# A change to a kernel

A Trainium2 kernel in Tile for eight cores. Each change is traced through the code before it is run; then its result is given, and at the end why.

## The reference

~~~python
import numpy as np
import jax
import jax.numpy as jnp
def _softmax(x, axis=-1):
    return jax.nn.softmax(x, axis=axis)
def _gelu(x):
    return jax.nn.gelu(x, approximate=True)
def _silu(x):
    return jax.nn.silu(x)
def _sigmoid(x):
    return jax.nn.sigmoid(x)
def _layernorm(x, axis=-1, eps=1e-05):
    m = jnp.mean(x, axis=axis, keepdims=True)
    v = jnp.var(x, axis=axis, keepdims=True)
    return (x - m) / jnp.sqrt(v + eps)
def _scatter_add(tgt, idx, src, axis=0):
    return tgt.at[idx].add(src)
def _segment_sum(src, seg, n):
    return jax.ops.segment_sum(src, seg, n)
kernel_name = 'mk_adaln_d1_jaxref_r8_0d29f3'
def setup_float32(seed: int=0):
    np.random.seed(seed)
    _w = jnp.asarray
    def _L0_attn_setup():
        import jax, jax.numpy as jnp
        import numpy as np
        EPS = 1.1920929e-07
        def _rms(x):
            return x * jax.lax.rsqrt(jnp.mean(x * x, axis=-1, keepdims=True) + EPS)
        key = jax.random.key(0)
        k0, k1, k2, k3 = jax.random.split(key, 4)
        B, S, D, DFF = (4, 256, 256, 1024)
        x = jax.random.normal(k0, (B, S, D), dtype=jnp.float32)
        w_qkv = jax.random.normal(k1, (3 * D, D), dtype=jnp.float32) * 0.02
        w_swiglu = jax.random.normal(k2, (2 * DFF, D), dtype=jnp.float32) * 0.02
        w_out = jax.random.normal(k3, (D, DFF), dtype=jnp.float32) * 0.02
        return {'x': x, 'w_qkv': w_qkv, 'w_swiglu': w_swiglu, 'w_out': w_out}
    _L0_attn_in = _L0_attn_setup()
    def _L0_ffn_setup():
        import jax, jax.numpy as jnp
        import numpy as np
        DIM_IN = 256
        DIM_HIDDEN = 1024
        key = jax.random.key(0)
        k_x, k_g, k_u, k_d = jax.random.split(key, 4)
        s_in = 1.0 / np.sqrt(DIM_IN)
        s_hid = 1.0 / np.sqrt(DIM_HIDDEN)
        x = jax.random.normal(k_x, (4, 256, DIM_IN), dtype=jnp.float32)
        w_gate = jax.random.uniform(k_g, (DIM_HIDDEN, DIM_IN), jnp.float32, -s_in, s_in)
        w_up = jax.random.uniform(k_u, (DIM_HIDDEN, DIM_IN), jnp.float32, -s_in, s_in)
        w_down = jax.random.uniform(k_d, (DIM_IN, DIM_HIDDEN), jnp.float32, -s_hid, s_hid)
        return {'x': x, 'w_gate': w_gate, 'w_up': w_up, 'w_down': w_down}
    _L0_ffn_in = _L0_ffn_setup()
    _L0_c = _w((lambda *s: np.random.randn(*s).astype(np.float32) * 0.05)(1, 256))
    _L0_wmod = _w((lambda *s: np.random.randn(*s).astype(np.float32) * 0.05)(256, 6 * 256) * 256 ** (-0.5))
    _d = {'L0_attn_x': _L0_attn_in['x'], 'L0_attn_w_qkv': _L0_attn_in['w_qkv'], 'L0_attn_w_swiglu': _L0_attn_in['w_swiglu'], 'L0_attn_w_out': _L0_attn_in['w_out'], 'L0_ffn_w_gate': _L0_ffn_in['w_gate'], 'L0_ffn_w_up': _L0_ffn_in['w_up'], 'L0_ffn_w_down': _L0_ffn_in['w_down'], 'L0_c': _L0_c, 'L0_wmod': _L0_wmod}
    _x0 = _d['L0_attn_x']
    _d['L0_attn_x'] = jax.random.normal(jax.random.fold_in(jax.random.key(0), 1), (1, 2048, 256), dtype=_x0.dtype)
    del _x0
    return _d
def reference_float32(L0_attn_x, L0_attn_w_qkv, L0_attn_w_swiglu, L0_attn_w_out, L0_ffn_w_gate, L0_ffn_w_up, L0_ffn_w_down, L0_c, L0_wmod):
    def _L0_attn_ref(x, w_qkv, w_swiglu, w_out):
        import jax, jax.numpy as jnp
        import numpy as np
        EPS = 1.1920929e-07
        def _rms(x):
            return x * jax.lax.rsqrt(jnp.mean(x * x, axis=-1, keepdims=True) + EPS)
        qkv = _rms(x) @ w_qkv.T
        q, k, v = jnp.split(qkv, 3, axis=-1)
        q = _rms(q)
        k = _rms(k)
        w = jnp.exp(k)
        kv_cum = jnp.cumsum(w * v, axis=1)
        w_cum = jnp.cumsum(w, axis=1)
        y = jax.nn.sigmoid(q) * (kv_cum / (w_cum + 1e-06))
        uv = y @ w_swiglu.T
        u, g = jnp.split(uv, 2, axis=-1)
        return x + u * jax.nn.silu(g) @ w_out.T
    def _L0_ffn_ref(x, w_gate, w_up, w_down):
        import jax, jax.numpy as jnp
        import numpy as np
        DIM_IN = 256
        DIM_HIDDEN = 1024
        gate = jnp.einsum('bsd,hd->bsh', x, w_gate)
        up = jnp.einsum('bsd,hd->bsh', x, w_up)
        gated = jax.nn.silu(gate) * up
        return jnp.einsum('bsh,dh->bsd', gated, w_down)
    x = L0_attn_x
    mod = (_silu(L0_c) @ L0_wmod).reshape(L0_c.shape[0], 6, 1, -1)
    sa, ca, ga, sb, cb, gb = (mod[:, 0], mod[:, 1], mod[:, 2], mod[:, 3], mod[:, 4], mod[:, 5])
    ga = (2 * (ga >= 0) - 1) * jnp.maximum(jnp.abs(ga), 0.25)
    gb = (2 * (gb >= 0) - 1) * jnp.maximum(jnp.abs(gb), 0.25)
    h = _layernorm(x, axis=-1) * (1 + ca) + sa
    x = x + ga * _L0_attn_ref(h, L0_attn_w_qkv, L0_attn_w_swiglu, L0_attn_w_out)
    h = _layernorm(x, axis=-1) * (1 + cb) + sb
    x = x + gb * _L0_ffn_ref(h, L0_ffn_w_gate, L0_ffn_w_up, L0_ffn_w_down)
    return x
_drawn_inputs = setup_float32
def setup_float32(seed=0):
    import zlib
    import numpy as np
    out = dict(_drawn_inputs(seed))
    spreads = {}
    factors = {'L0_attn_w_qkv': 8.0,
     'L0_attn_w_swiglu': 8.0,
     'L0_attn_w_out': 8.0,
     'L0_ffn_w_gate': 8.0,
     'L0_ffn_w_up': 8.0,
     'L0_ffn_w_down': 8.0}
    for name, (base, spread) in spreads.items():
        noise = np.random.default_rng([zlib.crc32(name.encode()), seed]).standard_normal(out[name].shape)
        drawn = base * np.exp(spread * noise) if base else spread * noise
        out[name] = jnp.asarray(drawn.astype(out[name].dtype))
    for name, factor in factors.items():
        out[name] = (out[name] * factor).astype(out[name].dtype)
    return out
def setup_inputs():
    return {k: jnp.asarray(v).astype(jnp.bfloat16) for k, v in setup_float32(0).items()}
def reference(**inputs):
    out = reference_float32(**{k: v.astype(jnp.float32) for k, v in inputs.items()})
    return jax.tree.map(lambda v: v.astype(jnp.bfloat16), out)
~~~

## The kernel

This version passes the check below.

~~~python
import concourse.bass as bass
from concourse import mybir
from concourse.libnrt import PhysicalAddress, logical_to_physical_core_id
from concourse.kernels.custom_comms.operand import get_peer_info
F32 = mybir.dt.float32
BF = mybir.dt.bfloat16
ALU = mybir.AluOpType
AF = mybir.ActivationFunctionType
ET = mybir.EngineType
CORES = 8
P = 128
D = 256
H = 1024
RMS_EPS = 1.1920929e-07
QK_SCALE = 4096.0
EPS2 = QK_SCALE * QK_SCALE * RMS_EPS
LN_EPS = 1e-05
GROUP = [list(range(CORES))]
ALL = ("core_a", "core_b", "hbm")
PIECES = ((0, 1, 8), (1, 1, 4), (1, 4, 8))
def input_shard_spec():
    return {
        "L0_attn_x": (None, ALL, None),
        "L0_attn_w_swiglu": (ALL, None),
        "L0_attn_w_out": (None, ALL),
        "L0_ffn_w_gate": (ALL, None),
        "L0_ffn_w_up": (ALL, None),
        "L0_ffn_w_down": (None, ALL),
    }
def _to_rank0(arm):
    base = arm.logical - arm.logical % CORES
    at = lambda r: PhysicalAddress.from_phys(
        logical_to_physical_core_id(base + r, arm.node_id_4) % 128, node_id=arm.node_id_4
    )
    return arm.logical % CORES, at
def kernel(tc, ins, outs):
    nc = tc.nc
    pe, act, dve, pool, sp = nc.tensor, nc.scalar, nc.vector, nc.gpsimd, nc.sync
    x_d = ins["L0_attn_x"]
    out = outs[0]
    with (
        tc.sbuf_pool(name="sb", bufs=1) as sb,
        tc.psum_pool(name="ps", bufs=1) as ps,
        tc.manual_schedule(engines={ET.PE, ET.Activation, ET.DVE}),
    ):
        def S(name, shape, dt=F32):
            return sb.tile(shape, dt, name=name)
        def B(i, name, shape, dt=F32):
            return ps.tile(list(shape), dt, name=name, tag=f"b{i}", bufs=1)
        x = S("x", [P, 2, D], BF)
        c_sb = S("c_sb", [P, 2], BF)
        wqkv = S("wqkv", [P, 6, D], BF)
        wqkv_v = ins["L0_attn_w_qkv"].rearrange("(c p) d -> p c d", p=P)
        wmod_v = ins["L0_wmod"].rearrange("(p k) (s c) -> p k s c", k=2, s=6)
        wmod_a = S("wmod_a", [P, 2, 2, D], BF)
        wmod_g = S("wmod_g", [P, 2, 2, D], BF)
        wmod_b = S("wmod_b", [P, 2, 2, D], BF)
        wsw = S("wsw", [P, 2, D], BF)
        wsh = S("wsh", [P, 4, D], BF)
        sp.dma_start(out=x[:], in_=x_d[0].rearrange("(t p) d -> p t d", p=P))
        act.dma_start(out=c_sb[:], in_=ins["L0_c"][0].rearrange("(p k) -> p k", k=2))
        act.preload_act_table_set("natural_log_exp_and_others")
        sp.dma_start(out=wqkv[:, 2:4], in_=wqkv_v[:, 2:4])
        sp.dma_start(out=wmod_a[:], in_=wmod_v[:, :, 0:2])
        sp.dma_start(out=wqkv[:, 4:6], in_=wqkv_v[:, 4:6])
        sp.dma_start(out=wsw[:], in_=ins["L0_attn_w_swiglu"].rearrange("(i p) d -> p i d", p=P))
        sp.dma_start(out=wqkv[:, 0:2], in_=wqkv_v[:, 0:2])
        sp.dma_start(out=wmod_g[:], in_=wmod_v[:, :, 2:6:3])
        sp.dma_start(out=wsh[:, 1, :], in_=ins["L0_ffn_w_gate"][:, :])
        sp.dma_start(out=wsh[:, 2, :], in_=ins["L0_ffn_w_up"][:, :])
        for i, w in ((0, "attn_w_out"), (3, "ffn_w_down")):
            sp.dma_start(
                out=wsh[:, i, :].rearrange("p (k f) -> p k f", k=2),
                in_=ins[f"L0_{w}"].rearrange("(k p) f -> p k f", k=2),
            )
        sp.dma_start(out=wmod_b[:], in_=wmod_v[:, :, 3:5])
        ones = S("ones", [P, P], BF)
        dve.memset(ones[:], 1.0)
        inv128 = S("inv128", [P, 2, P], BF)
        pool.memset(inv128[:], 1.0 / P)
        warm_rhs = S("warm_rhs", [P, 512], BF)
        dve.memset(warm_rhs[:], 0.0)
        ident = S("ident", [P, P], BF)
        pool.affine_select(
            out=ident[:], in_=ones[:], pattern=[[-1, P]], compare_op=ALU.is_equal, fill=0.0, base=0, channel_multiplier=1
        )
        eps_ln = S("eps_ln", [P, 1])
        dve.memset(eps_ln[:], LN_EPS)
        neg_half = S("neg_half", [P, 2])
        pool.memset(neg_half[:], -0.5)
        st2 = [S(f"st2_{t}", [P, 9]) for t in range(2)]
        for t in range(2):
            pool.memset(st2[t][:, 6:8], 0.0)
            pool.memset(st2[t][:, 8:9], D * LN_EPS)
        tri = S("tri", [P, P], BF)
        pool.affine_select(
            out=tri[:], in_=ones[:], pattern=[[1, P]], compare_op=ALU.is_ge, fill=0.0, base=0, channel_multiplier=-1
        )
        plus_a = S("plus_a", [P, 4])
        pool.memset(plus_a[:, 0:2], 0.0)
        pool.memset(plus_a[:, 2:4], 1.0)
        allt = [S(f"allt{i}", [P, CORES, 2]) for i in range(2)]
        ones8 = S("ones8", [P, CORES, CORES])
        pool.memset(ones8[:], 1.0)
        below = S("below", [P, CORES, CORES])
        pool.affine_select(
            out=below[:],
            in_=ones8[:],
            pattern=[[1, CORES], [-1, CORES]],
            compare_op=ALU.is_gt,
            fill=0.0,
            base=0,
            channel_multiplier=0,
        )
        cc_ = S("cc_", [P, 2])
        th = S("th", [P, 2])
        sc1 = S("sc1", [P, 2])
        sc2 = S("sc2", [P, 2])
        sc = S("sc", [P, 2], BF)
        pool.tensor_scalar(cc_[:], c_sb[:], -80.0, None, ALU.max)
        act.activation(th[:], cc_[:], AF.Exp, scale=-1.0)
        pid = pool.partition_id()
        before = S("before", [P, 1, CORES])
        pool.tensor_copy(before[:], below[:, bass.ds(pid, 1), :])
        warm_ps = B(6, "warm_ps", [P, 512])
        def warm(n, cols=512, dst=None):
            for _ in range(n):
                pe.matmul(
                    (warm_ps if dst is None else dst)[:, 0:cols],
                    lhsT=ones[:],
                    rhs=warm_rhs[:, 0:cols],
                    start=True,
                    stop=True,
                )
        def copy(eng, o, i, scale=1.0):
            if eng is dve:
                dve.tensor_copy(o, i)
            else:
                act.activation(o, i, AF.Copy, scale=scale)
        def mod_cols(m, w, sc):
            for i in range(4):
                for k in range(2):
                    pe.matmul(
                        m[:, i : i + 1],
                        lhsT=w[:, k, i // 2, (i % 2) * P : (i % 2 + 1) * P],
                        rhs=sc[:, k : k + 1],
                        start=k == 0,
                        stop=k == 1,
                    )
        warm(6)
        warm(1, 256)
        st = [S(f"st{t}", [P, 6]) for t in range(2)]
        mv = [S(f"mv{t}", [P, 2]) for t in range(2)]
        lnv = [S(f"lnv{t}", [P, 1]) for t in range(2)]
        rstd = [S(f"rstd{t}", [P, 1]) for t in range(2)]
        xn = [S(f"xn{t}", [P, D], BF) for t in range(2)]
        def xnorm(t):
            dve.tensor_scalar(xn[t][:], x[:, t, :], mv[t][:, 0:1], rstd[t][:], ALU.subtract, ALU.mult)
        dve.bn_stats(st[0][:], x[:, 0, :])
        dve.bn_aggr(mv[0][:], st[0][:])
        dve.bn_stats(st[1][:], x[:, 1, :])
        dve.tensor_scalar(sc1[:], th[:], 1.0, None, ALU.add)
        dve.bn_aggr(mv[1][:], st[1][:])
        dve.reciprocal(sc2[:], sc1[:])
        for t in range(2):
            act.activation(lnv[t][:], mv[t][:, 1:2], AF.Ln, bias=eps_ln[:])
            act.activation(rstd[t][:], lnv[t][:], AF.Exp, scale=-0.5)
        xnorm(0)
        dve.tensor_tensor(sc[:], sc2[:], c_sb[:], ALU.mult)
        xnorm(1)
        wqkvT = S("wqkvT", [P, 2, 3 * D], BF)
        def w_T(bank, c0):
            w_ps = B(bank, f"w_ps{c0}", [P, 2, 2, P], BF)
            for k in range(2):
                for c in range(2):
                    pe.transpose(w_ps[:, k, c, :], wqkv[:, c0 + c, k * P : (k + 1) * P], ident[:])
            return w_ps
        def wT_copy(eng, w_ps, c0, scale=1.0):
            copy(
                eng,
                wqkvT[:, :, c0 * P : (c0 + 2) * P],
                w_ps[:].rearrange("p k c m -> p k (c m)"),
                scale,
            )
        wk_ps = w_T(0, 2)
        wT_copy(act, wk_ps, 2, QK_SCALE)
        xT_ps = {(t, j): B(((4, 3), (2, 6))[t][j], f"xT_ps{t}{j}", [P, P], BF) for t in range(2) for j in range(2)}
        m_ps = B(7, "m_ps", [P, 4])
        mod_cols(m_ps, wmod_a, sc)
        for t, j in ((0, 1), (0, 0), (1, 0), (1, 1)):
            pe.transpose(xT_ps[t, j][:], xn[t][:, j * P : (j + 1) * P], ident[:])
        wv_ps = w_T(1, 4)
        mod_a = S("mod_a", [P, 4])
        dve.tensor_tensor(mod_a[:], m_ps[:], plus_a[:], ALU.add)
        hTs = {(t, j): S(f"hT{t}{j}", [P, P], BF) for t in range(2) for j in range(2)}
        hT = lambda t, j: hTs[t, j][:]
        for t, j in ((0, 1), (0, 0), (1, 0), (1, 1)):
            if j:
                act.activation(hT(t, j), xT_ps[t, j][:], AF.Identity, scale=mod_a[:, 3:4], bias=mod_a[:, 1:2])
            else:
                dve.tensor_scalar(hT(t, j), xT_ps[t, j][:], mod_a[:, 2:3], mod_a[:, 0:1], ALU.mult, ALU.add)
        wT_copy(dve, wv_ps, 4)
        sw = [S(f"sw{i}", [P, 2, P], BF) for i in range(2)]
        swall = [S(f"swall{i}", [P, CORES, 2, P], BF) for i in range(2)]
        woall = [S(f"woall{k}", [P, CORES, P], BF) for k in range(2)]
        wall = [S(f"wall{i}", [P, CORES, 2, P], BF) for i in range(3)]
        recv = [S(f"recv{i}", [P, CORES, D], BF) for i in range(2)]
        cc_cm = tc.collective(
            replica_groups=GROUP,
            shared_outs=[allt[0][:], allt[1][:], swall[0][:], swall[1][:], *(w[:] for w in woall), *(w[:] for w in wall), recv[0][:], recv[1][:]],
            sems=9 + len(PIECES),
        )
        cc = cc_cm.__enter__()
        def sw_T(dst, i):
            for k in range(2):
                pe.transpose(dst[:, k, :], wsw[:, i, k * P : (k + 1) * P], ident[:])
        def sw_send(i, ps_):
            copy(dve, sw[i][:].rearrange("p c m -> p (c m)"), ps_.rearrange("p c m -> p (c m)"))
        def sw_broadcast(i):
            return cc.remote_dma_broadcast_einops(
                swall[i][:], sw[i][:], remote_sem=cc.sems[(2, 4)[i]], repeat="R p c f -> S p R c f"
            )
        kk = [B((4, 6)[t], f"kk{t}", [P, D]) for t in range(2)]
        vv = B(3, "vv", [P, 2, D])
        def proj(dst, t, lo):
            for j in range(2):
                pe.matmul(
                    dst,
                    lhsT=hT(t, j),
                    rhs=wqkvT[:, j, lo : lo + D],
                    start=j == 0,
                    stop=j == 1,
                )
        gram = [B((7, 5)[t], f"gram{t}", [P, P]) for t in range(2)]
        for t in range(2):
            proj(kk[t][:], t, D)
            for j in range(2):
                pe.matmul(gram[t][:], lhsT=hT(t, j), rhs=hT(t, j), start=j == 0, stop=j == 1)
        wq_ps = w_T(0, 0)
        sw_ps = B(2, "sw_ps", [P, 2, P], BF)
        sw_T(sw_ps, 0)
        proj(vv[:, 0, :], 0, 2 * D)
        mg_ps = B(5, "mg_ps", [P, 4])
        mod_cols(mg_ps, wmod_g, sc)
        gu_ps = B(7, "gu_ps", [P, 6, P], BF)
        for i in range(2):
            for k in range(2):
                pe.transpose(gu_ps[:, 2 * i + k, :], wsh[:, 1 + i, k * P : (k + 1) * P], ident[:])
        proj(vv[:, 1, :], 1, 2 * D)
        shf = [S(f"shf{i}", [P, 2, P], BF) for i in range(3)]
        inc_w = {}
        def w_broadcast(i):
            inc_w[i] = cc.remote_dma_broadcast_einops(
                wall[i][:], shf[i][:], remote_sem=cc.sems[(1, 6, 7)[i]], repeat="R p c f -> S p R c f"
            )
        msq2 = S("msq2", [P, 2])
        msq = [msq2[:, t : t + 1] for t in range(2)]
        r2 = S("r2", [P, 2])
        r = [r2[:, t : t + 1] for t in range(2)]
        lo_ = [S(f"lo{t}", [P, 1]) for t in range(2)]
        rk = [S(f"rk{t}", [P, 1]) for t in range(2)]
        scr = S("scr", [P, D], BF)
        scr2 = S("scr2", [P, P], BF)
        ss = [S(f"ss{t}", [P, 1]) for t in range(4)]
        for t in range(2):
            act.activation(scr[:], kk[t][:], AF.Square, accum_out=ss[t][:])
        for t in range(2):
            dve.tensor_tensor_reduce(
                out=scr2[:],
                in0=gram[t][:],
                in1=ident[:],
                scale=EPS2 / D,
                scalar=EPS2 * RMS_EPS,
                op0=ALU.mult,
                op1=ALU.add,
                accum_out=msq[t],
            )
            pool.tensor_tensor(r[t], msq[t], neg_half[:, 0:1], ALU.pow)
        def rms_scale(t, dst, ln, ssq):
            return (
                lambda: act.activation(ln[:], ssq[:], AF.Ln, scale=1.0 / D, bias=msq[t]),
                lambda: act.activation(dst[:], ln[:], AF.Exp, scale=-0.5),
            )
        def rms_scales(dst, ln, ssq):
            for step in range(2):
                for t in range(2):
                    rms_scale(t, dst[t], ln[t], ssq[t])[step]()
        rms_scales(rk, lo_, ss[0:2])
        tri_r = [S(f"tri_r{t}", [P, P], BF) for t in range(2)]
        def tri_r_(t):
            dve.tensor_scalar(tri_r[t][:], tri[:], r[t], EPS2**0.5, ALU.mult, ALU.mult)
        dve.tensor_scalar(
            wqkvT[:, :, 0:D].rearrange("p k (c m) -> p k c m", c=2), wq_ps[:], -QK_SCALE, None, ALU.mult
        )
        sw_send(0, sw_ps[:])
        inc_s = sw_broadcast(0)
        mg = S("mg", [P, 4])
        dve.tensor_copy(mg[:], mg_ps[:])
        tri_r_(0)
        def gu_copy(i):
            copy(
                dve,
                shf[i][:].rearrange("p c m -> p (c m)"),
                gu_ps[:, 2 * i : 2 * i + 2].rearrange("p c m -> p (c m)"),
            )
        gu_copy(0)
        tri_r_(1)
        sgn = S("sgn", [P, 4])
        gabs = S("gabs", [P, 4])
        gate = S("gate", [P, 4])
        pool.tensor_scalar(sgn[:], mg[:], 0.0, -0.5, ALU.is_ge, ALU.add)
        pool.tensor_tensor(gabs[:], sgn[:], mg[:], ALU.mult)
        pool.tensor_scalar(gabs[:], gabs[:], 0.125, 4.0, ALU.max, ALU.mult)
        pool.tensor_tensor(gate[:], gabs[:], sgn[:], ALU.mult)
        dg = {0: S("dga", [P, 2, P], BF), 3: S("dgb", [P, 2, P], BF)}
        def diag(i, k):
            pool.tensor_scalar(dg[i][:, k, :], ident[:], gate[:, i // 3 * 2 + k : i // 3 * 2 + k + 1], None, ALU.mult)
        q_ps = [B((1, 2)[t], f"q_ps{t}", [P, D]) for t in range(2)]
        for t in range(2):
            proj(q_ps[t][:], t, 0)
        sw_T(gu_ps[:, 4:6], 1)
        vw = [S(f"vw{t}", [P, 2 * D], BF) for t in range(2)]
        tot = [S(f"tot{i}", [P, 2]) for i in range(2)]
        for t in range(2):
            act.activation(vw[t][:, D : 2 * D], kk[t][:], AF.Exp, scale=rk[t][:])
            dve.tensor_tensor(vw[t][:, 0:D], vv[:, t, :], vw[t][:, D : 2 * D], ALU.mult)
        t_ps = [B((6, 0)[i], "t_ps", [P, 2]) for i in range(2)]
        r_col = lambda t: tri_r[t][:, P - 1 : P]
        cw = B(4, "cw", [P, 2, 2 * P])
        ckv = B(5, "ckv", [P, 2, 2 * P])
        def cumsum(dst, lo, tris, row):
            for j in range(2):
                f = slice(lo + j * P, lo + (j + 1) * P)
                pe.matmul(dst[:, j, 0:P], lhsT=vw[0][:, f], rhs=tris[0], start=True, stop=True)
                pe.matmul(dst[:, j, P : 2 * P], lhsT=vw[0][:, f], rhs=row, start=True, stop=False)
                pe.matmul(dst[:, j, P : 2 * P], lhsT=vw[1][:, f], rhs=tris[1], start=False, stop=True)
        def sums(dst, lo, one_of):
            for j in range(2):
                f = slice(lo + j * P, lo + (j + 1) * P)
                for t in range(2):
                    pe.matmul(t_ps[dst][:, j : j + 1], lhsT=vw[t][:, f], rhs=one_of(t), start=t == 0, stop=t == 1)
        def tot_send(i):
            dve.tensor_copy(tot[i][:], t_ps[i][:])
            return cc.remote_dma_broadcast_einops(
                allt[i][:], tot[i][:], remote_sem=cc.sems[(0, 5)[i]], repeat="R p f -> S p R f"
            )
        sums(1, D, lambda t: ones[:, 0:1])
        inc1 = tot_send(1)
        cumsum(cw, D, (tri[:], tri[:]), ones[:])
        sums(0, 0, r_col)
        cumsum(ckv, 0, (tri_r[0][:], tri_r[1][:]), r_col(0).to_broadcast([P, P]))
        diag(0, 0)
        gu_copy(1)
        sw_send(1, gu_ps[:, 4:6])
        inc = tot_send(0)
        inc_s1 = sw_broadcast(1)
        w_broadcast(0)
        diag(0, 1)
        diag(3, 0)
        diag(3, 1)
        cc.wait_inc(cc.sems[5], inc1, acquire=[allt[1][:]])
        cc.wait_inc(cc.sems[0], inc, acquire=[allt[0][:]])
        cc.wait_inc(cc.sems[2], inc_s, acquire=[swall[0][:]])
        cc.wait_inc(cc.sems[4], inc_s1, acquire=[swall[1][:]])
        e = S("e", [P, 2, D], BF)
        lq = [S(f"lq{t}", [P, 1]) for t in range(2)]
        rq = [S(f"rq{t}", [P, 1]) for t in range(2)]
        ope = {}
        def e_(t, lo, hi):
            act.activation(e[:, t, lo:hi], q_ps[t][:, lo:hi], AF.Exp, scale=rq[t][:])
        def sq(t):
            act.activation(scr[:], q_ps[t][:], AF.Square, accum_out=ss[2 + t][:])
        lr = [rms_scale(t, rq[t], lq[t], ss[2 + t]) for t in range(2)]
        sq(0)
        lr[0][0]()
        sq(1)
        lr[0][1]()
        lr[1][0]()
        e_(0, 0, P)
        lr[1][1]()
        e_(0, P, D)
        e_(1, 0, P)
        e_(1, P, D)
        mb = []
        def one_T(t, j):
            bank = B(((0, 6), (3, 1))[t][j], f"ope{t}{j}", [P, P + 4])
            ope[t, j] = bank[:, 0:P]
            if t == j == 0:
                mb.append(bank[:, P : P + 4])
            pe.matmul(ope[t, j], lhsT=ones[:], rhs=inv128[:, 0], start=True, stop=False, skip_group_check=True)
        def e_T(t, j):
            pe.matmul(ope[t, j], lhsT=e[:, t, j * P : (j + 1) * P], rhs=ident[:], start=False, stop=True, skip_group_check=True)
        cwc = S("cwc", [P, 2, 2 * P])
        sh_ps = None
        def sh_T(i):
            for k in range(2):
                pe.matmul(
                    sh_ps[:, i // 3, k, :],
                    lhsT=wsh[:, i, k * P : (k + 1) * P],
                    rhs=dg[i][:, k, :],
                    start=True,
                    stop=True,
                )
        def sh_copy(dst, i):
            copy(dve, dst[:].rearrange("p c m -> p (c m)"), sh_ps[:, i // 3].rearrange("p c m -> p (c m)"))
        sho = [S(f"sho{k}", [P, P], BF) for k in range(2)]
        one_T(0, 0)
        one_T(0, 1)
        one_T(1, 0)
        e_T(0, 0)
        e_T(0, 1)
        copy(dve, cwc[:].rearrange("p j t -> p (j t)"), cw[:].rearrange("p j t -> p (j t)"))
        mod_b = S("mod_b", [P, 4])
        den = S("den", [P, 2, 2 * P])
        lden = S("lden", [P, 2, 2 * P])
        rden = S("rden", [P, 2, 2 * P])
        yT = S("yT", [P, 2, 2 * P], BF)
        carry = [S(f"carry{i}", [P, 1]) for i in range(4)]
        parts = S("parts", [P, 4, CORES])
        def carries(i):
            dve.tensor_tensor_reduce(
                out=parts[:, i, :],
                in0=allt[i // 2][:, :, i % 2],
                in1=before[:, 0, :],
                scale=1.0,
                scalar=1e-06 if i >= 2 else 0.0,
                op0=ALU.mult,
                op1=ALU.add,
                accum_out=carry[i][:],
            )
        carries(2)
        carries(3)
        o = {}
        def attn_x(t):
            o[t] = B((6, 7)[t], f"o{t}", [P, D])
            pe.matmul(o[t][:], lhsT=ident[:], rhs=x[:, t, :], start=True, stop=False)
        def attn_h(t):
            for j in range(2):
                pe.matmul(
                    o[t][:, j * P : (j + 1) * P],
                    lhsT=hT(t, j),
                    rhs=dg[0][:, j, :],
                    start=False,
                    stop=False,
                )
        one_T(1, 1)
        e_T(1, 0)
        attn_x(1)
        e_T(1, 1)
        def den_(t):
            ts = slice(t * P, (t + 1) * P)
            for j in range(2):
                if t == j == 0:
                    carries(0)
                dve.scalar_tensor_tensor(
                    den[:, j, ts], cwc[:, j, ts], carry[2 + j][:], ope[t, j], ALU.add, ALU.mult
                )
        den_(0)
        den_(1)
        attn_h(1)
        mod_cols(mb[0], wmod_b, sc)
        sh_ps = B(3, "sh_ps", [P, 2, 2, P])
        sh_T(0)
        sh_T(3)
        attn_x(0)
        attn_h(0)
        def ln_(t, j):
            ts = slice(t * P, (t + 1) * P)
            act.activation(lden[:, j, ts], den[:, j, ts], AF.Ln)
        def rcp_(t, j):
            ts = slice(t * P, (t + 1) * P)
            act.activation(rden[:, j, ts], lden[:, j, ts], AF.Exp, scale=-1.0)
        ln_(0, 0)
        rcp_(0, 0)
        ln_(0, 1)
        ln_(1, 0)
        rcp_(0, 1)
        ln_(1, 1)
        rcp_(1, 0)
        rcp_(1, 1)
        def y_(t):
            ts = slice(t * P, (t + 1) * P)
            for j in range(2):
                if t == 0 and j:
                    carries(1)
                    sho_send(0)
                dve.scalar_tensor_tensor(
                    yT[:, j, ts], ckv[:, j, ts], carry[j][:], rden[:, j, ts], ALU.add, ALU.mult
                )
        inc_o = {}
        def sho_send(k):
            copy(dve, sho[k][:], sh_ps[:, 0, k])
            inc_o[k] = cc.remote_dma_broadcast_einops(
                woall[k][:], sho[k][:], remote_sem=cc.sems[(3, 8)[k]], repeat="R p f -> S p R f"
            )
        y_(0)
        sho_send(1)
        dve.tensor_tensor(mod_b[:], mb[0], plus_a[:], ALU.add)
        w_broadcast(1)
        y_(1)
        act.preload_act_table_set("silu_and_others")
        def mm_T(dst, wT, lo, n, inT, t):
            for c in range(n):
                for k in range(2):
                    pe.matmul(
                        dst[:, c, :], lhsT=wT(lo + c, k), rhs=inT[:, k, t * P : (t + 1) * P], start=k == 0, stop=k == 1
                    )
        def gate_half(bank, lo, hi, t, inT, gW, pieces=1):
            g_ps = B(bank, "g_ps", [P, hi - lo, P])
            mm_T(g_ps, gW, lo, hi - lo, inT, t)
            s = sb.tile([P, 4, P], BF, name="s", tag="s", bufs=4)
            n = (hi - lo) // pieces
            for i in range(0, hi - lo, n):
                act.activation(s[:, i : i + n, :], g_ps[:, i : i + n, :], AF.Silu)
            return s
        def up_half(a, bank, lo, hi, t, inT, uW, s):
            u_ps = B(bank, "u_ps", [P, hi - lo, P])
            mm_T(u_ps, uW, lo, hi - lo, inT, t)
            def mult(pieces=1, of=None):
                n = (hi - lo) // pieces
                for i in range(0, hi - lo, n) if of is None else (of,):
                    dve.tensor_tensor(a[:, lo + i : lo + i + n, :], u_ps[:, i : i + n, :], s[:, i : i + n, :], ALU.mult)
            return mult
        def up_gate(a, lo, hi, t, banks, inT, gW, uW, late=False, pieces=1):
            s = gate_half(banks[0], lo, hi, t, inT, gW, pieces)
            mult = up_half(a, banks[1], lo, hi, t, inT, uW, s)
            if late:
                return mult
            mult(pieces)
        def up_gate1(a, gu, lo, t, inT, gW, uW):
            mm_T(gu[:, 0, 1:2], gW, lo + 1, 1, inT, t)
            mm_T(gu[:, 1], uW, lo, 2, inT, t)
            s = sb.tile([P, 4, P], BF, name="s", tag="s", bufs=4)
            act.activation(s[:, 0:2, :], gu[:, 0], AF.Silu)
            dve.tensor_tensor(a[:, lo : lo + 2, :], gu[:, 1], s[:, 0:2, :], ALU.mult)
        sg_w = lambda ch, k: swall[ch // 4][:, 4 + ch % 4, k, :]
        su_w = lambda ch, k: swall[ch // 4][:, ch % 4, k, :]
        fg_w = lambda ch, k: wall[0][:, ch, k, :]
        fu_w = lambda ch, k: wall[1][:, ch, k, :]
        A, Z = (0, 1), (2, 3)
        h2T = S("h2T", [P, 2, 2 * P], BF)
        a = [S(f"a{t}", [P, 8, P], BF) for t in range(2)]
        b = [S(f"b{t}", [P, 8, P], BF) for t in range(2)]
        res = [recv[0][:, 0, :], S("res1", [P, D], BF)[:]]
        xc = [S(f"xc_{t}", [P, D], BF) for t in range(2)]
        dr = [S(f"dr_{t}", [P, P], BF) for t in range(2)]
        def attn_mm(t, lo, hi):
            for k in range(2):
                for ch in range(lo, hi):
                    pe.matmul(
                        o[t][:, k * P : (k + 1) * P],
                        lhsT=a[t][:, ch, :],
                        rhs=woall[k][:, ch % 4 * 2 + ch // 4, :],
                        start=False,
                        stop=k == 1 and ch == 7,
                    )
        def ln2_stats(t):
            mv2 = S(f"mv2_{t}", [P, 2])
            dve.bn_stats(st2[t][:, 0:6], o[t][:])
            dve.bn_aggr(mv2[:], st2[t][:])
            rs = S(f"rs_{t}", [P, 1])
            pool.tensor_tensor(rs[:], mv2[:, 1:2], neg_half[:, 0:1], ALU.pow)
            nm = S(f"nm_{t}", [P, 1])
            dve.tensor_scalar(nm[:], mv2[:, 0:1], -1.0, None, ALU.mult)
            return nm, rs
        def ln2_center(t, nm, rs):
            act.activation(xc[t][:], o[t][:], AF.Identity, bias=nm[:])
        def ln2_norm(t, nm, rs):
            dve.tensor_scalar(dr[t][:], ident[:], rs[:], None, ALU.mult)
        x2_ps = {}
        def ln2_T(t, step):
            for j in range(2):
                if step == 0:
                    x2_ps[j] = B((3, (1, 5)[t])[j], f"x2_ps{t}{j}", [P, P])
                    pe.matmul(
                        x2_ps[j][:], lhsT=xc[t][:, j * P : (j + 1) * P], rhs=dr[t][:], start=True, stop=True
                    )
                    continue
                dst = h2T[:, j, t * P : (t + 1) * P]
                if j:
                    dve.tensor_scalar(dst, x2_ps[j][:], mod_b[:, 3:4], mod_b[:, 1:2], ALU.mult, ALU.add)
                else:
                    act.activation(dst, x2_ps[j][:], AF.Identity, scale=mod_b[:, 2:3], bias=mod_b[:, 0:1])
        N1 = 176
        x2b = S("x2b", [P, D - N1])
        d1b = {}
        def ffn_mm(t, lo, hi):
            n = N1 if t else D
            if t and lo == 0:
                d1b[0] = B(0, "d1b", [P, D - N1])
            for c0, c1 in ((0, n), (n, D))[: t + 1]:
                for ch in range(lo, hi):
                    pe.matmul(
                        d1b[0][:] if c0 else o[t][:, 0:n],
                        lhsT=b[t][:, ch, :],
                        rhs=wall[2][:, ch].rearrange("p k f -> p (k f)")[:, c0:c1],
                        start=c0 > 0 and ch == 0,
                        stop=c0 == 0 or ch == 7,
                        skip_group_check=c0 == 0,
                    )
        def result(t):
            if t:
                act.activation(res[1][:, 0:N1], o[1][:, 0:N1], AF.Copy)
                dve.tensor_tensor(res[1][:, N1:D], d1b[0][:], x2b[:], ALU.add)
            else:
                dve.tensor_copy(res[0], o[0][:])
        ups = [B(i, "u_ps", [P, 4, P]) for i in (1, 2)]
        gates = [B(i, "g_ps", [P, 4, P]) for i in (0, 5)]
        for k in range(2):
            for ch in range(8):
                pe.matmul(
                    ups[ch // 4][:, ch % 4],
                    lhsT=su_w(ch, k),
                    rhs=yT[:, k, 0:P],
                    start=k == 0 and ch % 4 == 0,
                    stop=k == 1,
                    skip_group_check=True,
                )
        for i in range(2):
            mm_T(gates[i], sg_w, 4 * i, 4, yT, 0)
        s00 = S("s00", [P, 8, P], BF)
        u00 = S("u00", [P, 7, P], BF)
        def s00_mult(lo, hi, u):
            dve.tensor_tensor(a[0][:, lo:hi, :], u, s00[:, lo:hi, :], ALU.mult)
        copy(dve, u00[:, 0:4, :], ups[0][:])
        copy(dve, u00[:, 4:7, :], ups[1][:, 0:3, :])
        for lo in range(0, 8, 2):
            act.activation(s00[:, lo : lo + 2, :], gates[lo // 4][:, lo % 4 : lo % 4 + 2, :], AF.Silu)
            s00_mult(lo, min(lo + 2, 7), u00[:, lo : min(lo + 2, 7), :])
        s00_mult(7, 8, ups[1][:, 3:4, :])
        gu10 = B(4, "gu", [P, 2, 2, P])
        g10_ps, u10_ps = {0: gu10[:, 0]}, {0: gu10[:, 1]}
        s10 = sb.tile([P, 4, P], BF, name="s", tag="s", bufs=4)
        def s10_up(lo):
            if lo:
                u10_ps[lo] = B(1, "u_ps", [P, 2, P])[:]
            mm_T(u10_ps[lo], su_w, lo, 2, yT, 1)
        def s10_gate(lo):
            if lo:
                g10_ps[lo] = B(0, "g_ps", [P, 2, P])[:]
            mm_T(g10_ps[lo], sg_w, lo, 2, yT, 1)
        def s10_silu(lo):
            act.activation(s10[:, lo : lo + 2, :], g10_ps[lo], AF.Silu)
        def s10_mult(lo):
            c = slice(lo, lo + 2)
            dve.tensor_tensor(a[1][:, c, :], u10_ps[lo], s10[:, c, :], ALU.mult)
        s10_gate(0)
        s10_up(0)
        s10_silu(0)
        s10_mult(0)
        copy(act, shf[2][:].rearrange("p c m -> p (c m)"), sh_ps[:, 1].rearrange("p c m -> p (c m)"))
        w_broadcast(2)
        for k in range(2):
            cc.wait_inc(cc.sems[(3, 8)[k]], inc_o[k], acquire=[woall[k][:]])
        attn_mm(0, 0, 2)
        attn_mm(0, 2, 4)
        attn_mm(0, 4, 6)
        attn_mm(0, 6, 7)
        attn_mm(0, 7, 8)
        l0 = ln2_stats(0)
        s10_gate(2)
        s10_silu(2)
        s11 = gate_half(2, 4, 6, 1, yT, sg_w)
        s10_up(2)
        s10_mult(2)
        m11 = up_half(a[1], 5, 4, 6, 1, yT, su_w, s11)
        m11(2, of=0)
        ln2_center(0, *l0)
        ln2_norm(0, *l0)
        m11(2, of=1)
        up_gate(a[1], 6, 8, 1, (3, 4), yT, sg_w, su_w)
        attn_mm(1, 0, 3)
        ln2_T(0, 0)
        attn_mm(1, 3, 4)
        attn_mm(1, 4, 6)
        attn_mm(1, 6, 8)
        ln2_T(0, 1)
        l1 = ln2_stats(1)
        for i in range(3):
            cc.wait_inc(cc.sems[(1, 6, 7)[i]], inc_w[i], acquire=[wall[i][:]])
        f00 = up_gate(b[0], 0, 4, 0, Z, h2T, fg_w, fu_w, late=True)
        ln2_center(1, *l1)
        f00()
        ln2_norm(1, *l1)
        up_gate(b[0], 4, 6, 0, A, h2T, fg_w, fu_w)
        up_gate(b[0], 6, 8, 0, (4, 2), h2T, fg_w, fu_w)
        copy(act, x2b[:], o[1][:, N1:D])
        ffn_mm(0, 0, 2)
        ln2_T(1, 0)
        ffn_mm(0, 2, 6)
        ffn_mm(0, 6, 8)
        ln2_T(1, 1)
        result(0)
        up_gate(b[1], 0, 4, 1, A, h2T, fg_w, fu_w)
        s = gate_half(2, 4, 6, 1, h2T, fg_w)
        m4 = up_half(b[1], 3, 4, 5, 1, h2T, fu_w, s)
        s1 = gate_half(4, 6, 8, 1, h2T, fg_w)
        m5 = up_half(b[1], 5, 5, 6, 1, h2T, fu_w, s[:, 1:2, :])
        m6 = up_half(b[1], 6, 6, 8, 1, h2T, fu_w, s1)
        m4()
        m5()
        m6()
        ffn_mm(1, 0, 4)
        ffn_mm(1, 4, 6)
        ffn_mm(1, 6, 8)
        result(1)
        out_v = out[0].rearrange("(r t p) d -> t p r d", t=2, p=P)
        act.dma_start(out=out_v[1, :, 0, :], in_=res[1])
        for arm in tc.SwitchCoreId([ET.Pool, ET.SP], n=128):
            rank, at = _to_rank0(arm)
            if rank:
                peer = get_peer_info(arm.pa, at(0))
                for i, (t, lo, hi) in enumerate(PIECES):
                    if lo <= rank < hi:
                        cc.remote_dma(
                            recv[t][:, rank, :],
                            res[t],
                            remote_sem=cc.sems[9 + i],
                            pid=peer.peer_pid,
                            routing_id=peer.peer_routing_id,
                            dma_engine_mask=peer.peer_dma_mask,
                        )
            else:
                for i, (t, lo, hi) in enumerate(PIECES):
                    n = sum(get_peer_info(at(q), arm.pa).peer_dma_mask.bit_count() for q in range(lo, hi))
                    cc.wait_inc(cc.sems[9 + i], n, acquire=[recv[t][:, lo:hi]])
                    first = t if lo == 1 else lo
                    sp.dma_start(out=out_v[t, :, first:hi, :], in_=recv[t][:, first:hi])
        sp.keepalive_nop([sp.lower_ap(ap) for ap in (allt[0][:], allt[1][:], swall[0][:], swall[1][:], *(w[:] for w in wall), *(w[:] for w in woall), recv[1][:, 1:CORES, :])])
        sp.clobber_nop([sp.lower_ap(ap) for ap in (tot[0][:], tot[1][:], sw[0][:], sw[1][:], *(w[:] for w in shf), *(w[:] for w in sho), *res)])
        cc_cm.__exit__(None, None, None)
~~~

## The check

Each version is built for the chip and then run in the instruction-level simulator with its race detector on. The run must end, and the outputs must be finite and agree with the reference within bounds. A version can fail by a data race, a semaphore race, a deadlock, NaN or inf, wrong values, a read of memory that it has not written, or a refusal by the build. The simulator fills memory that was never written with NaN and refuses most reads of bytes that still belong to an earlier tile. Tile gives a tile its slot at its first write; tiles of one tag take their slots in the order in which the code first writes them, while other ready work may be reordered; a deadlock over slots is found when the kernel is built.

## Change 1, to the kernel above

~~~diff
--- before.py
+++ after.py
@@ -137,15 +137,16 @@
                 dve.tensor_copy(o, i)
             else:
                 act.activation(o, i, AF.Copy, scale=scale)
-        def mod_cols(m, w, sc):
+        def mod_cols(m, w, sc, start=True):
             for i in range(4):
                 for k in range(2):
                     pe.matmul(
                         m[:, i : i + 1],
                         lhsT=w[:, k, i // 2, (i % 2) * P : (i % 2 + 1) * P],
                         rhs=sc[:, k : k + 1],
-                        start=k == 0,
+                        start=start and k == 0,
                         stop=k == 1,
+                        skip_group_check=not start,
                     )
         warm(6)
         warm(1, 256)
@@ -385,7 +386,7 @@
         def one_T(t, j):
             bank = B(((0, 6), (3, 1))[t][j], f"ope{t}{j}", [P, P + 4])
             ope[t, j] = bank[:, 0:P]
-            if t == j == 0:
+            if (t, j) == (0, 1):
                 mb.append(bank[:, P : P + 4])
             pe.matmul(ope[t, j], lhsT=ones[:], rhs=inv128[:, 0], start=True, stop=False, skip_group_check=True)
         def e_T(t, j):
@@ -408,6 +409,7 @@
         one_T(0, 1)
         one_T(1, 0)
         e_T(0, 0)
+        mod_cols(mb[0], wmod_b, sc, start=False)
         e_T(0, 1)
         copy(dve, cwc[:].rearrange("p j t -> p (j t)"), cw[:].rearrange("p j t -> p (j t)"))
         mod_b = S("mod_b", [P, 4])
@@ -452,17 +454,18 @@
             for j in range(2):
                 if t == j == 0:
                     carries(0)
+                if t == 0 and j:
+                    dve.tensor_tensor(mod_b[:], mb[0], plus_a[:], ALU.add)
                 dve.scalar_tensor_tensor(
                     den[:, j, ts], cwc[:, j, ts], carry[2 + j][:], ope[t, j], ALU.add, ALU.mult
                 )
         den_(0)
         den_(1)
         attn_h(1)
-        mod_cols(mb[0], wmod_b, sc)
+        attn_x(0)
         sh_ps = B(3, "sh_ps", [P, 2, 2, P])
         sh_T(0)
         sh_T(3)
-        attn_x(0)
         attn_h(0)
         def ln_(t, j):
             ts = slice(t * P, (t + 1) * P)
@@ -495,7 +498,6 @@
             )
         y_(0)
         sho_send(1)
-        dve.tensor_tensor(mod_b[:], mb[0], plus_a[:], ALU.add)
         w_broadcast(1)
         y_(1)
         act.preload_act_table_set("silu_and_others")
~~~

### Trace

1. Hunks in order.
- `mod_cols` gains `start=True`. With False, no matmul carries a start and `skip_group_check` is on.
- `one_T`: `mb` moves from columns 128:132 of `ope00` (bank 0) to those of `ope01` (bank 6).
- `mod_cols(mb[0], wmod_b, sc, start=False)` is inserted on PE between `e_T(0, 0)` and `e_T(0, 1)`.
- `den_`: the `mod_b` add enters DVE ahead of the (0,1) multiply.
- PE: the old `mod_cols` goes, and `attn_x(0)` moves ahead of `sh_T(0)`.
- The late `mod_b` add goes. No semaphore or wait changes.

2. `start=start and k == 0`. The earlier calls, `mod_cols(m_ps, wmod_a, sc)` and `mod_cols(mg_ps, wmod_g, sc)`, take the default: start on k=0 and the group check on, as before. The new call has start False for all eight matmuls. Its names exist in time: `one_T(0, 1)` appends `mb[0]` before the call, and `wmod_b` and `sc` are written by a DMA and by DVE far above. That DMA depends on nothing remote.

3. Can the first matmul of each `mb` column add to stale data? Bank 6 earlier held `warm_ps`, `xT_ps11`, `kk1` and `t_ps[0]`, so old bits and bytes may be there. `one_T(0, 1)` issues `start=True` on columns 0:128 with 128 output partitions. The Trainium skill's PSUM page states that such a start clears the bits of the whole 2 KiB bank over every quadrant written, leaving the data. Columns 128:132 are therefore clear. For i=0, k=0 overwrites column 128 and sets its bit, then k=1 adds. For i=1 the same happens in column 129, and for i=3 in column 131. Matmuls complete in program order. The sum is right.

4. Does anything start in bank 6 between that clear and the last `mod_cols` matmul? PE order is `one_T(0,0)` in bank 0, `one_T(0,1)` in bank 6, `one_T(1,0)` in bank 3, `e_T(0,0)` in bank 0, then `mod_cols`. None does. Conversely, does `mod_cols` spoil the open sum in columns 0:128? It has no start, so it clears nothing, and it sets bits only in 128:132. `e_T(0, 1)` still finds its bits set and adds to the 1/128 product. Its own `skip_group_check=True` and that of the new call cover the interleaving.

5. Is the moved `mod_b` add ordered against PE? It reads bank 6 after `e_T(0, 1)` in program order. PE writes columns 0:128 in that bank, DVE reads 128:132, both inside tile `ope01`. Tile orders a same-bank pair of two engines within one tensor, so DVE waits for `e_T(0, 1)`. The next bank 6 write is `attn_x(0)`, which takes the slot as tile `o0` and waits for the accessors of `ope01`: the add and the (0,1) multiply, both earlier in the code. No collision and no read after release. The add has one PSUM input, `mb[0]`; `plus_a` is in SBUF.

6. Could the new order lock? DVE runs `cwc` copy, `carries(2)`, `carries(3)`, `carries(0)`, den(0,0), `mod_b`, den(0,1), den(1,0), den(1,1). PE runs `mod_cols`, `e_T(0,1)`, `one_T(1,1)`, `e_T(1,0)`, `attn_x(1)`, `e_T(1,1)`, `attn_h(1)`, then `attn_x(0)`. All PE work that the DVE run needs precedes `attn_x(0)`, and `attn_x(0)` needs only den(0,1). `sh_T(0)` then needs bank 3 from den(1,0). DVE reaches `sho_send(0)` only after these. No cycle appears.

7. Does `attn_x(0)` ahead of `sh_T` disturb `o0`? It starts bank 6; `sh_T` starts only in bank 3; `attn_h(0)` then adds to set bits in bank 6. Bank 7's `o1` is untouched.

8. Removed late pieces: `mod_b` is read only in `ln2_T(…, 1)`, far after the new write. Bank 0 loses its late use, so for that bank `gates[0]` waits only for den(0,0). `sho_send(1)` and `w_broadcast(1)` had no dependence on the removed add. Tile widths stay 132 floats, or 528 bytes, in one bank.

9. No fault is found. The riskiest access is the startless `mod_cols` into bank 6; it is closed by `start=True` in `one_T(0, 1)`, which clears the bank, and by the absence of another start before it. The `mod_b` read is closed by its place before `attn_x(0)`. The forecast is that the version passes.

Verdict before the run: it passes the check (chance of passing: 93 in 100).

### Result

The version passed the check.

## Why change 1 passed

A near version gave wrong values:

~~~text
AssertionError: relative error 6.164518e+00 > 2e-2
assert 6.164518212647328 < 0.02
~~~

From that version to this one:

~~~diff
--- before.py
+++ after.py
@@ -138,5 +138,5 @@
             else:
                 act.activation(o, i, AF.Copy, scale=scale)
-        def mod_cols(m, w, sc):
+        def mod_cols(m, w, sc, start=True):
             for i in range(4):
                 for k in range(2):
@@ -145,6 +145,7 @@
                         lhsT=w[:, k, i // 2, (i % 2) * P : (i % 2 + 1) * P],
                         rhs=sc[:, k : k + 1],
-                        start=k == 0,
+                        start=start and k == 0,
                         stop=k == 1,
+                        skip_group_check=not start,
                     )
         warm(6)
@@ -409,5 +410,5 @@
         one_T(1, 0)
         e_T(0, 0)
-        mod_cols(mb[0], wmod_b, sc)
+        mod_cols(mb[0], wmod_b, sc, start=False)
         e_T(0, 1)
         copy(dve, cwc[:].rearrange("p j t -> p (j t)"), cw[:].rearrange("p j t -> p (j t)"))
~~~

The easiest place to break was bank 6 between `one_T(0, 1)` and `e_T(0, 1)`. `one_T` opens a sum in columns 0:128 with `start=True, stop=False`; `ones` times `inv128` gives 128 × 1/128 = 1. `e_T(0, 1)`, with `start=False`, must add the transposed `e` to that 1. The inserted `mod_cols` writes columns 128:132 of the same bank in between.

The deciding rule is the Trainium skill's PSUM page: on trn2 a start clears the written-bits of the whole bank over the quadrants written, and a matmul without a start overwrites where the bit is clear. `start=start and k == 0`, with `start=False` at the call, keeps the open sum's bits set. The bits of 128:132 are already clear from `one_T(0, 1)`, so each column's k=0 overwrites and k=1 adds.

The near version called `mod_cols(mb[0], wmod_b, sc)` with `start=k == 0`. Its starts cleared the bits of 0:128, so `e_T(0, 1)` overwrote and `ope[0, 1]` held `e` instead of 1 + `e`. The denominator lost its 1. The message reports only a relative error of 6.164518, not the place; the three differing hunks tie it there.

In the earlier passing kernel the same call came after `e_T(0, 0)` had finished the sum in bank 0.

The trace in hindsight. The forecast was right, and by the real cause. Steps 3 and 4 decided it: `one_T(0, 1)` clears the bank, and the startless `mod_cols` clears nothing before `e_T(0, 1)`. The near version's wrong values confirm the danger that step 4 tested.

Step 4 says "adds to the 1/128 product": the stored product is 1, since 128 terms of 1/128 are summed. Step 6 says "`attn_x(0)` needs only den(0,1)": bank 6 also waits for the `mod_b` add, as step 5 itself lists; the add precedes den(0,1) on DVE, so no cycle follows.

The pass settles, at the build, the doubt on slot order and, in the simulator, the one on the moved `mod_b` read; a run on a chip is not run. No step rested on a left-out line.

To carry over. When a matmul group moves into a PSUM bank where another sum is still open on the same quadrants, check that none of its matmuls has a start, and that an earlier start already cleared the bits of its own columns or those columns hold zeros.
